# A change to a kernel

A Trainium2 kernel in raw Bass for eight cores. Each change is traced through the code before it is run; then its result is given, and at the end why.

## The inputs

From the reference program:

~~~python
kernel_name = 'mk_recurrent_d1_jaxref_r8_4ffe1e'
~~~

The reference program's inputs, by name, type and shape, before any split over the cores:

~~~text
L0_attn_hidden_states: float32 [1, 1024, 512]
L0_attn_q_a_w: float32 [512, 192]
L0_attn_q_a_norm_w: float32 [192]
L0_attn_q_b_w: float32 [192, 6144]
L0_attn_kv_a_w: float32 [512, 128]
L0_attn_kv_a_norm_w: float32 [64]
L0_attn_kv_b_w: float32 [64, 8192]
L0_attn_o_w: float32 [4096, 512]
L0_attn_idx_wq_w: float32 [512, 2048]
L0_attn_idx_wk_w: float32 [512, 128]
L0_attn_idx_weights_w: float32 [512, 16]
L0_ffn_W_base: float32 [512, 512]
L0_ffn_b_base: float32 [512]
L0_ffn_W_router: float32 [8, 512]
L0_ffn_lora_A: float32 [8, 16, 512]
L0_ffn_lora_B: float32 [8, 512, 16]
~~~

## The kernel

This version passes the check below. Parts that the changes do not touch are left out, as marked.

~~~python
from contextlib import ExitStack
import concourse.bass as bass
from concourse import mybir
F32 = mybir.dt.float32
F32R = mybir.dt.float32r
F16 = mybir.dt.float16
BF16 = mybir.dt.bfloat16
I32 = mybir.dt.int32
U32 = mybir.dt.uint32
ALU = mybir.AluOpType
ACT = mybir.ActivationFunctionType
AX = mybir.AxisListType.X
NCORES = 8
P = 128
S, HID = 1024, 512
NT = S // P
HC = HID // P
H, NOPE, ROPE, VD = 32, 128, 64, 128
QR, KVR = 192, 64
Q2 = QR - P
IH, ID, TOPK = 16, 128, 128
E, R = 8, 16
EPS = 1e-5
ROWS = S // NCORES
NQ, RB = 8, ROWS // 8
ORDER = [0, 7, 1, 6, 2, 5, 3, 4]
HALF = ROWS // 2
NHP = IH // 2
NGRP, GH = 4, 8
NB, BH = 4, 8
BP = BH // 2
TILES = NGRP * NQ
CIW, CRT, CLO = QR, QR + IH, QR + IH + E
NOWN = CLO + E * R
SCALE = float(NOPE + ROPE) ** -0.5
IW_SCALE = float(IH) ** -0.5 * float(ID) ** -0.5
LORA_SCALE = 2.0
FUTURE = -3.0e38
TAKEN = -3.4e38
BAR = -3.2e38
MASKED = -1.0e30
ROUNDS = TOPK // 8
SWAP = [i ^ 1 for i in range(32)]
NBUF = 4
SRING = 6
def extent(b):
    return P * (b + 1)
def block_of(i):
    return ORDER[i % NQ]
def mask_at(b):
    return sum(extent(k) for k in range(b))
def chunks_of(b):
    n = b + 1
    return [(0, n)] if n <= 4 else [(0, (n + 1) // 2), ((n + 1) // 2, n // 2)]
CHUNKS = [(i, b0, nb) for i in range(TILES) for b0, nb in chunks_of(block_of(i))]
FIRST_CHUNK = [min(n for n, c in enumerate(CHUNKS) if c[0] == i) for i in range(TILES)]
LAST_CHUNK = [max(n for n, c in enumerate(CHUNKS) if c[0] == i) for i in range(TILES)]
MASK_PIECES = [(b, lo, min(lo + 512, extent(b))) for b in ORDER for lo in range(0, extent(b), 512)]
MASK_DONE = {b: max(m for m, piece in enumerate(MASK_PIECES) if piece[0] == b) + 1 for b in ORDER}
LATE_BATCHES = (2, 3)
NPAIR = H // 2
ROPE_AFTER = 10
EARLY_PAIRS = 14
def attention_plan():
    chunks = [[n for n, c in enumerate(CHUNKS) if c[0] == i] for i in range(TILES)]
    fill_at = {}
    for k, b in enumerate(LATE_BATCHES):
        for at, what in ((0, "pe"), (2, "c"), (3, "ph")):
            fill_at.setdefault(at + 4 * k, []).append((what, b))
    for k, pair in enumerate(range(EARLY_PAIRS, NPAIR)):
        fill_at.setdefault(5 + 3 * k, []).append(("vo", pair))
    for g in range(NGRP):
        work = [("ot", g)] + [("f", g, j) for j in range(GH // 2) if g < NGRP - 1]
        for at, w in zip((0, 1, 3, 5, 7), work):
            fill_at.setdefault(NQ * (g + 1) + 1 + at, []).append(w)
    def scores(i):
        masks = [("m", m) for m, piece in enumerate(MASK_PIECES) if piece[0] == ORDER[i]] if i < NQ else []
        return [("s", i)] + masks
    plan = [w for k in (0, 1) for i in (0, 1) for w in scores(i) if (w[0] == "m") == k] + fill_at.pop(0)
    for i in range(TILES + 1):
        fill = fill_at.pop(i, [])
        if i < TILES:
            plan += [("t", n) for n in chunks[i]]
        plan += fill[:1]
        if i + 2 < TILES:
            plan += scores(i + 2)
        if i:
            plan += [("av", n) for n in chunks[i - 1]]
        plan += fill[1:]
    for at in sorted(fill_at):
        plan += fill_at[at]
    return plan
PLAN = attention_plan()
RING = ("m", "t", "ot", "vo")
RING_USES = [w for w in PLAN if w[0] in RING]
def build(nc, A):
    with ExitStack() as ctx:
        def sb(name, shape, dt=F32):
            return ctx.enter_context(nc.sbuf_tensor(name, shape, dt))
        def sem(name):
            return ctx.enter_context(nc.semaphore(name))
        ps = ctx.enter_context(nc.psum_tensor("ps", [P, 8, 512], F32))
        xown = sb("xown", [P, HID])
        xoT = sb("xoT", [P, HC, P])
        wearly = sb("wearly", [P, HC * NOWN + 2 * HC * P])
        wown = wearly[:, 0:HC * NOWN].rearrange("p (c n) -> p c n", c=HC)
        ikw = wearly[:, HC * NOWN:HC * (NOWN + P)].rearrange("p (c n) -> p c n", c=HC)
        kvw = wearly[:, HC * (NOWN + P):].rearrange("p (c n) -> p c n", c=HC)
        xreg = sb("xreg", [P, NT * HID])
        treg = sb("treg", [P, HC * S])
        ireg = sb("ireg", [P, HC * IH * ID])
        hreg = sb("hreg", [P, 2, BH * 256])
        pairw = sb("pairw", [P, 2, 2, BP * P])
        Wc = sb("Wc", [P, 2, 2, BP * P])
        Kh = [sb(f"K{k}h", [P, S], F32R) for k in "TF"]
        Kl = [sb(f"K{k}l", [P, S], F32R) for k in "TF"]
        Vhl = sb("Vhl", [P, NT, 2, KVR], F16)
        Qh = sb("Qh", [P, H * P], F32R)
        Ql = sb("Ql", [P, H * P], F32R)
        qT = sb("qT", [P, 2, P])
        acc = sb("acc", [P, S])
        Sm = sb("Sm", [P, 2, S])
        maskb = sb("maskb", [P, S], BF16)
        ident = sb("ident", [P, P])
        Sel = sb("Sel", [P, NQ, P], BF16)
        pj = sb("pj", [P, NOWN])
        qn = sb("qn", [P, QR])
        hwsb = sb("hwsb", [P, E * R])
        hwT = sb("hwT", [P, P])
        ropeC = sb("ropeC", [P, P])
        ropeS = sb("ropeS", [P, P])
        OT = pairw[:, 0, :, :]
        rowpos = sb("rowpos", [P, 3])
        wkcol = sb("wkcol", [P, 3])
        cf, m1, m2 = (sb(n, [P, BP * P]) for n in ("cf", "m1", "m2"))
        small = sb("small", [P, 304])
        den = sb("den", [P, TILES])
        rden = sb("rden", [P, TILES])
        nmax = sb("nmax", [P, TILES])
        top8 = sb("top8", [P, 8])
        xin = xreg[:, :].rearrange("p (t d) -> p t d", t=NT)
        WbT = xreg[:, 0:HC * HID].rearrange("p (c n) -> p c n", c=HC)
        at = HC * HID
        loraB = xreg[:, at:at + HID]; at += HID
        pjk = xreg[:, at:at + NT * P].rearrange("p (t n) -> p t n", t=NT); at += NT * P
        ktab = xreg[:, at:at + NT * ROPE].rearrange("p (t a n) -> p t a n", t=NT, a=2); at += NT * ROPE
        assert at <= NT * HID
        mrep = xreg[:, 0:mask_at(NQ) // 2].bitcast(BF16)
        assert mask_at(NQ) // 2 <= HC * HID + HID
        xnT = treg[:, :].rearrange("p (c s) -> p c s", c=HC)
        Kf = treg[:, 0:4 * 512].rearrange("p (a n) -> p a n", a=4)
        Pr = [treg[:, S:S + 512], treg[:, 0:S]]
        PTh = treg[:, 2 * S:2 * S + NBUF * 256].bitcast(F16).rearrange("p (a n) -> p a n", a=NBUF)
        PTl = treg[:, 3 * S:3 * S + NBUF * 256].bitcast(F16).rearrange("p (a n) -> p a n", a=NBUF)
        iqw = ireg[:, :].rearrange("p (j c n) -> p j c n", j=4, c=HC)
        Wvo = ireg[:, :].rearrange("p (k n) -> p k n", k=NPAIR)
        VOW = 2 * (HID + KVR)
        vow = [ireg[:, HC * IH * ID - (5 - k) * VOW:HC * IH * ID - (4 - k) * VOW] for k in range(5)]
        vow += [hreg[:, :, :].rearrange("p a n -> p (a n)")[:, k * VOW:(k + 1) * VOW] for k in range(3)]
        vow += [xreg[:, HC * HID + HID:HC * HID + HID + VOW]]
        headw = [hreg[:, k, :].rearrange("p (h n) -> p h n", h=BH) for k in range(2)]
        iqh, iql = Qh[:, 0:IH * P], Ql[:, 0:IH * P]
# ... lines 163 to 169 left out
        Sm2 = [Sm[:, 1, 0:512], Sm[:, 0, :]]
        xnown = Sm[:, 1, 0:HID]
        cmask = sb("cmask", [P, P], BF16)
        On = sb("On", [P, NQ, KVR])
        wqb = sb("wqb", [P, QR])
        bias = wearly[:, 0:HID]
        zbuf = wearly[:, HID:2 * HID]
        ebuf = wearly[:, 2 * HID:3 * HID]
        gate = zbuf
        yout = ebuf
        Qv = [q[:, :].rearrange("p (g b h r) -> p g b h r", g=NGRP, b=NQ, h=GH) for q in (Qh, Ql)]
        (s_xo, s_wown, s_ikw, s_kvw, s_const, s_wkcol, s_bias, s_wb) = map(
            sem, "s_xo s_wown s_ikw s_kvw s_const s_wkcol s_bias s_wb".split())
        s_x = [sem(f"s_x{k}") for k in range(4)]
        s_iqw = [sem(f"s_iqw{k}") for k in range(4)]
        s_pairw = [sem(f"s_pairw{k}") for k in range(2)]
        s_headw = [sem(f"s_headw{k}") for k in range(2)]
        s_vow = [sem(f"s_vow{k}") for k in range(len(vow))]
        s_out = sem("s_out")
        (s_init, s_ident, s_keypos, s_bn, s_mv, s_var, s_sd, s_rs, s_xn, s_xna, s_xt, s_xc, s_pj, s_pjc, s_vec, s_pool,
         s_ik, s_ikh, s_ikl, s_iq, s_iqh, s_iql, s_sc, s_relu, s_acc, s_upper, s_index) = map(sem, (
             "s_init s_ident s_keypos s_bn s_mv s_var s_sd s_rs s_xn s_xna s_xt s_xc s_pj s_pjc s_vec s_pool "
             "s_ik s_ikh s_ikl s_iq s_iqh s_iql s_sc s_relu s_acc s_upper s_index").split())
        (s_sq, s_ms, s_rt, s_qn, s_hw, s_logit, s_ex, s_qt, s_qtc, s_ckv, s_ckvc, s_ksq, s_kms, s_krt, s_krec, s_rk, s_lat, s_lat2, s_krope,
         s_vh, s_v, s_kt, s_kth, s_ktf, s_ktl, s_wc, s_wcc, s_c, s_cf, s_ch, s_cl, s_pe, s_rot, s_rope, s_ph, s_pl,
         s_ffn, s_zc, s_z, s_e, s_e1, s_re, s_top, s_mask, s_mrep, s_mrepc) = map(sem, (
             "s_sq s_ms s_rt s_qn s_hw s_logit s_ex s_qt s_qtc s_ckv s_ckvc s_ksq s_kms s_krt s_krec s_rk s_lat s_lat2 s_krope "
             "s_vh s_v s_kt s_kth s_ktf s_ktl s_wc s_wcc s_c s_cf s_ch s_cl s_pe s_rot s_rope s_ph s_pl "
             "s_ffn s_zc s_z s_e s_e1 s_re s_top s_mask s_mrep s_mrepc").split())
        (s_s, s_masked, s_exp, s_pt, s_hi, s_lo, s_av, s_rden, s_on, s_ott, s_ot, s_vo, s_voc, s_f, s_last, s_y) = map(sem, (
            "s_s s_masked s_exp s_pt s_hi s_lo s_av s_rden s_on s_ott s_ot s_vo s_voc s_f s_last s_y").split())
        s_zero = sem("s_zero")
        block = ctx.enter_context(nc.Block())
        WCB = [(2, 3), (4, 5)]
        CB, PB = (6, 6, 7, 7), (7, 1, 7, 7)
        VOB = [7] + [(7, 0, 1)[p % 3] for p in range(NPAIR - 1)]
        FFNB = 0
        KTB = (2, 3, 4, 5)
        SBANK = [slice(2, 3), slice(0, 2)]
        TBANK, OBANK, FBANK, LASTBANK = (4, 5, 6), 3, 7, (0, 1)
        def places(b, part):
            hs = slice((b % 2) * BP, (b % 2) * BP + BP)
            even = slice(0, 64) if part == 0 else slice(64, P)
            odd = slice(64, P) if part == 0 else slice(0, 64)
            return (even, 2 * (b // 2), hs), (odd, 2 * (b // 2) + 1, hs)
        VOW_AT = (0, 1, 2, 3, 4, 8, 5, 6, 7, 2, 3, 4, 5, 6, 7, 8)
        VOW_LOADS = [VOW_AT[:p].count(at) + 1 for p, at in enumerate(VOW_AT)]
        VOW_FREE = [max((k for k in range(p) if VOW_AT[k] == at), default=None) for p, at in enumerate(VOW_AT)]
        IQB = (5, 6, 0, 1)
        LN_GROUPS = ((0, 1), (1, 5), (5, 9))
        LN_ACT = (3, 4, 7, 8)
        UNITS = [(hp, half, lo) for hp in range(NHP) for half, lo in ((0, 0), (1, 0), (1, 512))]
        @block.sync
        def _(sp):
            sp.dma_start(xown[:, :], A["xown"]).then_inc(s_xo, 16)
            sp.dma_start(wown, A["wown"]).then_inc(s_wown, 16)
            xv = A["x"].rearrange("(t p) d -> p t d", p=P)
            def key_rows(k):
                sp.dma_start(xin[:, 2 * k:2 * k + 2, :], xv[:, 2 * k:2 * k + 2, :]).then_inc(s_x[k], 16)
            def index_weights(j):
                sp.dma_start(iqw[:, j], A["iqw"][j]).then_inc(s_iqw[j], 16)
            key_rows(0)
            key_rows(1)
            index_weights(0)
            key_rows(2)
            sp.dma_start(ikw, A["ikw"]).then_inc(s_ikw, 16)
            key_rows(3)
            for dst, src in ((wqb[:, :], A["wq_norm"].partition_broadcast(P)), (ropeC[:, :], A["ropeC"]), (ropeS[:, :], A["ropeS"]),
                             (rowpos[:, :], A["rowpos"])):
                sp.dma_start(dst, src).then_inc(s_const, 16)
            for j in range(1, 4):
                index_weights(j)
            sp.dma_start(kvw, A["kvw"]).then_inc(s_kvw, 16)
            sp.wait_ge(s_init, 2)
            for half in range(2):
                for col in (half, 2):
                    sp.dma_start(wkcol[half * KVR:(half + 1) * KVR, col:col + 1],
                                 A["wkv_norm"].rearrange("(n a) -> n a", a=1)).then_inc(s_wkcol, 16)
            sp.wait_ge(s_xt, NT + 1)
            sp.dma_start(ktab, A["ktab"]).then_inc(s_wb, 16)
            for b in range(2):
                sp.dma_start(headw[b], A["headw"][b]).then_inc(s_headw[b], 16)
                sp.dma_start(pairw[:, b], A["pairw"][b]).then_inc(s_pairw[b], 16)
            sp.dma_start(WbT, A["WbT"]).then_inc(s_wb, 16)
            sp.dma_start(loraB, A["lora_B"]).then_inc(s_wb, 16)
            sp.wait_ge(s_pj, 1)
            sp.dma_start(bias, A["b_base"].partition_broadcast(P)).then_inc(s_bias, 16)
            def vo_weights(p):
                sp.dma_start(vow[VOW_AT[p]], A["vow"][p]).then_inc(s_vow[VOW_AT[p]], 16)
            sp.wait_ge(s_iq, 4)
            for p in range(5):
                vo_weights(p)
            for b in LATE_BATCHES:
                sp.wait_ge(s_wc, b - 1)
                sp.dma_start(headw[b % 2], A["headw"][b]).then_inc(s_headw[b % 2], 16)
            for b in LATE_BATCHES:
                sp.wait_ge(s_pe, b - 1)
                sp.dma_start(pairw[:, b % 2], A["pairw"][b]).then_inc(s_pairw[b % 2], 16)
            sp.wait_ge(s_lat, NT)
            sp.wait_ge(s_krope, 1)
            vo_weights(5)
            sp.wait_ge(s_wc, NB)
            for p in range(6, 9):
                vo_weights(p)
            for p in range(9, NPAIR):
                sp.wait_ge(s_vo, VOW_FREE[p] + 1)
                vo_weights(p)
            for k in range(2):
                sp.wait_ge(s_y, k + 1)
                sp.dma_start(A["out"][:, k * 256:(k + 1) * 256], yout[:, k * 256:(k + 1) * 256]).then_inc(s_out, 16)
            sp.wait_ge(s_out, 32)
        @block.gpsimd
        def _(pool):
            G = nc.gpsimd
            links = [0]
            def link(ins):
                links[0] += 1
                ins.then_inc(s_pool, 1)
                pool.wait_ge(s_pool, links[0])
            G.memset(ident[:, :], 0.0).then_inc(s_init, 1)
            G.memset(wkcol[:, :], 1.0).then_inc(s_init, 1)
            pool.wait_ge(s_init, 1)
            G.affine_select(out=ident[:, :], in_=ident[:, :], compare_op=ALU.not_equal, fill=1.0,
                            base=0, pattern=[[-1, P]], channel_multiplier=1).then_inc(s_ident, 1)
            G.iota(keypos.bitcast(I32), pattern=[[1, S]], base=0, channel_multiplier=0).then_inc(s_keypos, 1)
            G.iota(small[:, 280:288].bitcast(I32), pattern=[[1, E]], base=0, channel_multiplier=0).then_inc(s_keypos, 1)
            pool.wait_ge(s_ident, 1)
            G.tensor_copy(Sel[:, :, :].rearrange("p b (h r) -> p b h r", h=GH),
                          ident[:, :].rearrange("p (b r) -> p b r", b=NQ).unsqueeze(2).broadcast_to([P, NQ, GH, RB])).then_inc(s_init, 1)
            link(G.memset(acc[0:HALF, 512:S], FUTURE))
            G.memset(qT[Q2:P, 1, :], 0.0).then_inc(s_zero, 1)
            pool.wait_ge(s_zero, 1)
            G.memset(Wc[Q2:P, :, 1, :], 0.0).then_inc(s_zero, 1)
            pool.wait_ge(s_zero, 2)
            def low_queries(b, part, full, s_high, s_low):
                pool.wait_ge(s_high, 2 * b + 2)
                for k, (pp, g, hs) in enumerate(places(b, part)):
                    G.tensor_tensor(Qv[1][pp, g, :, hs, :].rearrange("p b h r -> p h b r"),
                                    full[pp, :].rearrange("p (h b r) -> p h b r", h=BP, b=NQ),
                                    Qv[0][pp, g, :, hs, :].bitcast(F32).rearrange("p b h r -> p h b r"), ALU.subtract).then_inc(s_low, 1)
                    pool.wait_ge(s_low, 2 * b + k + 1)
            def rotate(b):
                m2v = m2[:, :].rearrange("p (h n) -> p h n", h=BP)
                pool.wait_ge(s_rot, 2 * b + 2)
                link(G.tensor_tensor(m2v, m2v, ropeS[:, :].unsqueeze(1).broadcast_to([P, BP, P]), ALU.mult))
                G.tensor_tensor(m1[:, :], m1[:, :], m2[:, :], ALU.add).then_inc(s_rope, 1)
                pool.wait_ge(s_rope, b + 1)
            def queries(b):
                rotate(b)
                low_queries(b, 0, cf, s_ch, s_cl)
                low_queries(b, 1, m1, s_ph, s_pl)
            pool.wait_ge(s_ckvc, 2)
            pool.wait_ge(s_index, 1)
            pool.wait_ge(s_wb, 48)
            kp = pjk[:, :, KVR:P].rearrange("p t (i a) -> p t i a", a=2)
            ro = kbuf[:, :, KVR:P].rearrange("p t (i a) -> p t i a", a=2)
            kt4 = kcross.rearrange("p t (i a) -> p t i a", a=2)
            cos, sin = ktab[:, :, 0, :], ktab[:, :, 1, :]
# ... lines 328 to 330 left out
            link(G.tensor_tensor(kt4[:, :, :, 1], kp[:, :, :, 0], sin, ALU.mult))
            G.tensor_tensor(ro[:, :, :, 0], ro[:, :, :, 0], kt4[:, :, :, 0], ALU.subtract)
            G.tensor_tensor(ro[:, :, :, 1], ro[:, :, :, 1], kt4[:, :, :, 1], ALU.add).then_inc(s_krope, 1)
            pool.wait_ge(s_kms, 1)
            pool.wait_ge(s_krec, 1)
            kms, krec, kr = small[:, 216:224], small[:, 232:240], small[:, 200:208]
            link(G.tensor_tensor(kr, krec, krec, ALU.mult))
            link(G.tensor_tensor(kr, kr, kms, ALU.mult))
            link(G.tensor_scalar(kr, kr, -0.5, 1.5, ALU.mult, ALU.add))
            G.tensor_tensor(kr, kr, krec, ALU.mult).then_inc(s_rk, 1)
            pool.wait_ge(s_vh, 1)
            pool.wait_ge(s_lat, NT)
            G.tensor_tensor(Vhl[:, :, 1, :], kbuf[:, :, 0:KVR], Vhl[:, :, 0, :], ALU.subtract).then_inc(s_v, 1)
            pool.wait_ge(s_v, 1)
            queries(0)
            for k in range(4):
                cols = slice((k % 2) * 512, (k % 2) * 512 + 512)
                pool.wait_ge(s_kth, k + 1)
                pool.wait_ge(s_ktf, k + 1)
                G.tensor_tensor(Kl[k // 2][:, cols], Kf[:, k, :], Kh[k // 2][:, cols].bitcast(F32), ALU.subtract).then_inc(s_ktl, 1)
                pool.wait_ge(s_ktl, k + 1)
            pool.wait_ge(s_zc, 1)
            pool.wait_ge(s_bias, 16)
            G.tensor_tensor(zbuf, zbuf, bias, ALU.add).then_inc(s_z, 1)
            pool.wait_ge(s_z, 1)
            queries(1)
            pool.wait_ge(s_e, 1)
            G.tensor_scalar(ebuf, ebuf, 1.0, None, ALU.add).then_inc(s_e1, 1)
            pool.wait_ge(s_e1, 1)
            for b in LATE_BATCHES:
                queries(b)
        @block.scalar
        def _(act):
            def copy(out, in_):
                return nc.scalar.activation(out, in_, ACT.Copy)
            def deviation(k):
                lo, hi = LN_GROUPS[k]
                act.wait_ge(s_var, k + 1)
                nc.scalar.activation(small[:, 32 + lo:32 + hi], small[:, 20 + lo:20 + hi], ACT.Sqrt).then_inc(s_sd, 1)
            def transposed(t):
                act.wait_ge(s_xt, t + 1)
                src = ps[:, t % 2, :].rearrange("p (c n) -> p c n", c=HC)
                copy(xoT[:, :, :] if t == 0 else xnT[:, :, (t - 1) * P:t * P], src).then_inc(s_xc, 1)
            def normed(t, group):
                act.wait_ge(s_rs, group)
                nc.scalar.activation(xin[:, t - 1, :], xin[:, t - 1, :], ACT.Identity, scale=small[:, 128 + t:129 + t],
                                     bias=small[:, 240 + t:241 + t]).then_inc(s_xna, 1)
            def index_queries(j):
                act.wait_ge(s_iq, j + 1)
                copy(iqh[:, j * 512:(j + 1) * 512], ps[:, IQB[j], :]).then_inc(s_iqh, 1)
# ... lines 381 to 411 left out
            def index_heads(lo, hi):
                for u in range(3 * lo, 3 * hi):
                    act.wait_ge(s_sc, u + 1)
                    b = 2 + u % SRING
                    nc.scalar.activation(ps[:, b, :], ps[:, b, :], ACT.Relu).then_inc(s_relu, 1)
# ... lines 417 to 430 left out
            for t in range(NT):
                nc.scalar.activation(ktmp[:, t, :], pjk[:, t, 0:KVR], ACT.Square, accum_out=small[:, 208 + t:209 + t]).then_inc(s_ksq, 1)
            def products(b):
                act.wait_ge(s_wc, b + 1)
                if b >= 2:
                    act.wait_ge(s_c, b - 1)
                copy(Wc[:, b % 2, 0, :], ps[:, WCB[b % 2][0], :]).then_inc(s_wcc, 1)
                for a in range(2):
                    n = BP // 2 * P
                    copy(Wc[0:Q2, b % 2, 1, a * n:(a + 1) * n], ps[a * Q2:(a + 1) * Q2, WCB[b % 2][1], 0:n]).then_inc(s_wcc, 1)
            def high(b, part, full):
                for pp, g, hs in places(b, part):
                    copy(Qv[0][pp, g, :, hs, :].rearrange("p b h r -> p h b r"),
                         full[pp, :].rearrange("p (h b r) -> p h b r", h=BP, b=NQ)).then_inc(s_ch if part == 0 else s_ph, 1)
            def latent_queries(b):
                act.wait_ge(s_c, b + 1)
                if b:
                    act.wait_ge(s_cl, 2 * b)
                copy(cf[:, :], ps[:, CB[b], :]).then_inc(s_cf, 1)
                act.wait_ge(s_cf, b + 1)
                high(b, 0, cf)
            def rope_queries(b):
                act.wait_ge(s_rope, b + 1)
                high(b, 1, m1)
            def whole_and_high_keys(k):
                cols = slice((k % 2) * 512, (k % 2) * 512 + 512)
                scale = wkcol[:, k // 2:k // 2 + 1]
                act.wait_ge(s_kt, k + 1)
                nc.scalar.activation(Kh[k // 2][:, cols], ps[:, KTB[k], :], ACT.Copy, scale=scale).then_inc(s_kth, 1)
                nc.scalar.activation(Kf[:, k, :], ps[:, KTB[k], :], ACT.Copy, scale=scale).then_inc(s_ktf, 1)
            def vo_products(p, bank):
                act.wait_ge(s_vo, p + 1)
                nc.scalar.activation(Wvo[:, p, :], ps[:, bank, :], ACT.Copy, scale=wkcol[:, 2:3]).then_inc(s_voc, 1)
            products(0)
            products(1)
# ... lines 466 to 469 left out
            for t in range(NT):
                nc.scalar.activation(kbuf[:, t, 0:KVR], pjk[:, t, 0:KVR], ACT.Copy, scale=small[:, 200 + t:201 + t]).then_inc(s_lat, 1)
            act.wait_ge(s_lat, NT)
            copy(kbuf[:, :, P:192], kbuf[:, :, 0:KVR]).then_inc(s_lat2, 1)
            copy(Vhl[:, :, 0, :], kbuf[:, :, 0:KVR]).then_inc(s_vh, 1)
            products(2)
            products(3)
# ... lines 477 to 493 left out
            def exp(i):
                act.wait_ge(s_masked, i + 1)
                if i >= 2:
                    act.wait_ge(s_pt, LAST_CHUNK[i - 2] + 1)
                n = extent(block_of(i))
                nc.scalar.activation(Pr[i % 2][:, 0:n], Sm2[i % 2][:, 0:n], ACT.Exp, bias=nmax[:, i:i + 1], scale=-1.0,
                                     accum_out=den[:, i:i + 1]).then_inc(s_exp, 1)
            act.wait_ge(s_ktl, 4)
            use = 0
            for w in PLAN:
# ... lines 504 to 509 left out
                if w[0] not in RING:
                    continue
                bank = TBANK[use % len(TBANK)]
                use += 1
                if w[0] == "m":
                    b, lo, hi = MASK_PIECES[w[1]]
                    act.wait_ge(s_mrep, w[1] + 1)
                    copy(mrep[:, mask_at(b) + lo:mask_at(b) + hi], ps[:, bank, 0:hi - lo]).then_inc(s_mrepc, 1)
                    continue
                if w[0] == "t":
                    n = w[1]
                    i, b0, nb = CHUNKS[n]
                    act.wait_ge(s_pt, n + 1)
                    if n >= NBUF:
                        act.wait_ge(s_av, n - NBUF + 1)
                    copy(PTh[:, n % NBUF, 0:nb * P], ps[:, bank, 0:nb * P]).then_inc(s_hi, 1)
                    if n == LAST_CHUNK[i] and i + 1 < TILES:
                        exp(i + 1)
                elif w[0] == "ot":
                    g = w[1]
                    act.wait_ge(s_ott, g + 1)
                    if g >= 2:
                        act.wait_ge(s_f, GH // 2 * (g - 1))
                    src = ps[:, bank, :].rearrange("p (b h r) -> p b h r", b=NQ // 2, h=GH)
                    dst = OT[:, g % 2].rearrange("p (h b r) -> p b h r", h=GH // 2, b=NQ)
                    for odd in range(2 if g < NGRP - 1 else 1):
                        for k in range(2):
                            copy(dst[k * KVR:(k + 1) * KVR, odd::2], src[odd * KVR:(odd + 1) * KVR, :, k * 4:k * 4 + 4]).then_inc(s_ot, 1)
                else:
                    vo_products(w[1], bank)
        @block.vector
        def _(dve):
            V = nc.vector
            links = [0]
            def link(ins):
                links[0] += 1
                ins.then_inc(s_vec, 1)
                dve.wait_ge(s_vec, links[0])
            def rsqrt_refine(out, x, root, t):
                link(V.reciprocal(t, root))
                link(V.tensor_tensor(out, t, t, ALU.mult))
                link(V.tensor_tensor(out, out, x, ALU.mult))
                link(V.tensor_scalar(out, out, -0.5, 1.5, ALU.mult, ALU.add))
                link(V.tensor_tensor(out, out, t, ALU.mult))
            stats, mv = small[:, 72:126], small[:, 0:18]
            def source(t):
                return xown[:, :] if t == 0 else xin[:, t - 1, :]
            def statistics(lo, hi):
                for t in range(lo, hi):
                    if t == 0:
                        dve.wait_ge(s_xo, 16)
                    else:
                        dve.wait_ge(s_x[(t - 1) // 2], 16)
                    V.bn_stats(stats[:, 6 * t:6 * t + 6], source(t)).then_inc(s_bn, 1)
                for t in range(lo, hi):
                    dve.wait_ge(s_bn, t + 1)
                    V.bn_aggr(mv[:, 2 * t:2 * t + 2], stats[:, 6 * t:6 * t + 6]).then_inc(s_mv, 1)
            def variance(k):
                lo, hi = LN_GROUPS[k]
                dve.wait_ge(s_mv, hi)
                V.tensor_scalar(small[:, 20 + lo:20 + hi], mv.rearrange("p (t a) -> p t a", a=2)[:, lo:hi, 1], EPS, None,
                                ALU.add).then_inc(s_var, 1)
            def deviation(k):
                lo, hi = LN_GROUPS[k]
                dve.wait_ge(s_sd, k + 1)
                dve.wait_ge(s_var, k + 1)
                rsqrt_refine(small[:, 128 + lo:128 + hi], small[:, 20 + lo:20 + hi], small[:, 32 + lo:32 + hi], small[:, 140 + lo:140 + hi])
            def normed(lo, hi):
                for t in range(lo, hi):
                    V.tensor_scalar(xnown if t == 0 else xin[:, t - 1, :], source(t), mv[:, 2 * t:2 * t + 1],
                                    small[:, 128 + t:129 + t], ALU.subtract, ALU.mult).then_inc(s_xn, 1)
            def centre(k):
                lo, hi = LN_GROUPS[k]
                V.scalar_tensor_tensor(small[:, 240 + lo:240 + hi], mv.rearrange("p (t a) -> p t a", a=2)[:, lo:hi, 0], -1.0,
                                       small[:, 128 + lo:128 + hi], ALU.mult, ALU.mult).then_inc(s_rs, 1)
# ... lines 585 to 606 left out
            def index_queries(j):
                cols = slice(j * 512, (j + 1) * 512)
                dve.wait_ge(s_iqh, j + 1)
                V.tensor_tensor(iql[:, cols], ps[:, IQB[j], :], iqh[:, cols].bitcast(F32), ALU.subtract).then_inc(s_iql, 1)
            index_queries(0)
            dve.wait_ge(s_sq, 1)
# ... lines 613 to 621 left out
            link(V.tensor_reduce(small[:, 51:52], lg, AX, ALU.max))
            V.tensor_scalar(small[:, 56:64], lg, small[:, 51:52], None, ALU.subtract).then_inc(s_logit, 1)
            def index_keys(k):
                cols = slice(k * 512, (k + 1) * 512)
                dve.wait_ge(s_ikh, k + 1)
                V.tensor_tensor(ikl[:, cols], ps[:, 3 + k, :], ikh[:, cols].bitcast(F32), ALU.subtract).then_inc(s_ikl, 1)
            index_keys(0)
            dve.wait_ge(s_rt, 1)
# ... lines 630 to 632 left out
            def index_heads(lo, hi):
                for u in range(3 * lo, 3 * hi):
                    hp, half, key = UNITS[u]
                    a = acc2[half][:, key:key + 512]
                    dve.wait_ge(s_relu, u + 1)
                    if u >= 3:
                        dve.wait_ge(s_acc, u - 2)
                    V.scalar_tensor_tensor(a, ps[:, 2 + u % SRING, :], iw[:, half, hp:hp + 1], a, ALU.mult, ALU.add).then_inc(s_acc, 1)
# ... lines 641 to 669 left out
            def rotate(b):
                pe = ps[:, PB[b], :]
                dve.wait_ge(s_pe, b + 1)
                if b:
                    dve.wait_ge(s_pl, 2 * b)
                else:
                    dve.wait_ge(s_krope, 1)
                V.stream_shuffle(m2[:, :], pe, SWAP).then_inc(s_rot, 1)
                V.tensor_tensor(m1[:, :].rearrange("p (h n) -> p h n", h=BP), pe.rearrange("p (h n) -> p h n", h=BP),
                                ropeC[:, :].unsqueeze(1).broadcast_to([P, BP, P]), ALU.mult).then_inc(s_rot, 1)
            for k in range(ROUNDS):
                V.max(top8[:, :], acc[:, :]).then_inc(s_top, 1)
                dve.wait_ge(s_top, 2 * k + 1)
                V.match_replace(acc[:, :], top8[:, :], acc[:, :], TAKEN).then_inc(s_top, 1)
                if k == 3:
                    dve.wait_ge(s_ksq, NT)
                    V.tensor_scalar(small[:, 216:224], small[:, 208:216], 1.0 / KVR, EPS, ALU.mult, ALU.add).then_inc(s_kms, 1)
                if k == 4:
                    dve.wait_ge(s_krt, 1)
# ... lines 689 to 695 left out
            def masked(i):
                b = block_of(i)
                n = extent(b)
                if i < NQ:
                    dve.wait_ge(s_mrepc, MASK_DONE[b])
                dve.wait_ge(s_s, i + 1)
                if i >= 2:
                    dve.wait_ge(s_exp, i - 1)
                src = ps[:, SBANK[i % 2], :].rearrange("p a n -> p (a n)")[:, 0:n]
                V.tensor_tensor_reduce(Sm2[i % 2][:, 0:n], src, mrep[:, mask_at(b):mask_at(b) + n],
                                       -SCALE, 3.0e38, ALU.add, ALU.min, nmax[:, i:i + 1]).then_inc(s_masked, 1)
            def norm(i):
                dve.wait_ge(s_av, LAST_CHUNK[i] + 1)
                V.reciprocal(rden[:, i:i + 1], den[:, i:i + 1]).then_inc(s_rden, 1)
                dve.wait_ge(s_rden, i + 1)
                if i >= NQ:
                    dve.wait_ge(s_ott, i // NQ)
                V.tensor_scalar(On[:, block_of(i), :], ps[:, OBANK, 0:KVR], rden[:, i:i + 1], None,
                                ALU.mult).then_inc(s_on, 1)
            use = 0
            for w in PLAN:
                if w[0] in RING:
                    bank = TBANK[use % len(TBANK)]
                    use += 1
                if w[0] == "pe":
                    rotate(w[1])
                elif w[0] == "s":
                    masked(w[1])
                elif w[0] == "t":
                    n = w[1]
                    i, b0, nb = CHUNKS[n]
                    dve.wait_ge(s_hi, n + 1)
                    V.tensor_tensor(PTl[:, n % NBUF, 0:nb * P], ps[:, bank, 0:nb * P], PTh[:, n % NBUF, 0:nb * P],
                                    ALU.subtract).then_inc(s_lo, 1)
                elif w[0] == "av" and w[1] == LAST_CHUNK[CHUNKS[w[1]][0]]:
                    norm(CHUNKS[w[1]][0])
                elif w[0:2] == ("f", 0):
                    cols = slice(w[2] * P, (w[2] + 1) * P)
                    dve.wait_ge(s_e1, 1)
                    V.reciprocal(ebuf[:, cols], ebuf[:, cols]).then_inc(s_re, 1)
                    dve.wait_ge(s_re, w[2] + 1)
                    link(V.tensor_tensor(gate[:, cols], zbuf[:, cols], ebuf[:, cols], ALU.mult))
            dve.wait_ge(s_ott, NGRP)
            dve.wait_ge(s_f, GH // 2 * (NGRP - 2))
            src = ps[:, bank, :].rearrange("p (b h r) -> p b h r", b=NQ // 2, h=GH)
            dst = OT[:, (NGRP - 1) % 2].rearrange("p (h b r) -> p b h r", h=GH // 2, b=NQ)
            for k in range(2):
                V.tensor_copy(dst[k * KVR:(k + 1) * KVR, 1::2], src[KVR:P, :, k * 4:k * 4 + 4]).then_inc(s_ot, 1)
            dve.wait_ge(s_f, NPAIR - GH // 2)
            link(V.tensor_tensor(yout, ps[:, FBANK, :], gate, ALU.mult))
            link(V.tensor_tensor(yout, yout, xown[:, :], ALU.add))
            for k in range(2):
                cols = slice(k * 256, (k + 1) * 256)
                dve.wait_ge(s_last, k + 1)
                link(V.tensor_tensor(gate[:, cols], ps[:, LASTBANK[k], 0:256], gate[:, cols], ALU.mult))
                V.tensor_tensor(yout[:, cols], yout[:, cols], gate[:, cols], ALU.add).then_inc(s_y, 1)
        @block.tensor
        def _(pe):
            T = nc.tensor
            def mm(out, lhsT, rhs, start=True, stop=True):
                return T.matmul(out, lhsT, rhs, start=start, stop=stop)
            def own_projections():
                pe.wait_ge(s_wown, 16)
                pe.wait_ge(s_xc, 1)
                for c in range(HC):
                    last = mm(ps[:, 2, 0:NOWN], xoT[:, c, :], wown[:, c, :], c == 0, c == HC - 1)
                last.then_inc(s_pj, 1)
            def index_keys(k):
                pe.wait_ge(s_ikw, 16)
                pe.wait_ge(s_xc, 4 * k + 5)
                for c in range(HC):
                    last = mm(ps[:, 3 + k, :], ikw[:, c, :], xnT[:, c, k * 512:(k + 1) * 512], c == 0, c == HC - 1)
                last.then_inc(s_ik, 1)
            def transposes(t):
                if t in LN_ACT:
                    pe.wait_ge(s_xna, LN_ACT.index(t) + 1)
                else:
                    pe.wait_ge(s_xn, sum(k not in LN_ACT for k in range(t + 1)))
                if t >= 2:
                    pe.wait_ge(s_xc, t - 1)
                src = xnown if t == 0 else xin[:, t - 1, :]
                for c in range(HC):
                    last = T.transpose(ps[:, t % 2, c * P:(c + 1) * P], src[:, c * P:(c + 1) * P], ident[:, :])
                last.then_inc(s_xt, 1)
            pe.wait_ge(s_ident, 1)
            def index_queries(j):
                pe.wait_ge(s_iqw[j], 16)
                pe.wait_ge(s_xc, NT + 1 if j >= 2 else 1)
                out = ps[:, IQB[j], :].rearrange("p (n a h r) -> p n h a r", n=2, a=2, h=2)
                for k in range(4):
                    for c in range(HC):
                        last = mm(out[:, k // 2, k % 2], iqw[:, j, c, k * P:(k + 1) * P], xoT[:, c, :], c == 0, c == HC - 1)
                last.then_inc(s_iq, 1)
# ... lines 789 to 798 left out
            def index_heads(lo, hi):
                for u in range(3 * lo, 3 * hi):
                    hp, half, key = UNITS[u]
                    pe.wait_ge(s_iql, max(hp // 2 + 1, 2))
                    pe.wait_ge(s_ikl, 2 if u else 1)
                    if u == 0:
                        pe.wait_ge(s_pjc, 1)
# ... lines 806 to 810 left out
                    mm(out, iql[:, q], ikh[:, keys], False, False)
                    mm(out, iqh[:, q], ikl[:, keys], False, True).then_inc(s_sc, 1)
            index_queries(2)
            index_queries(3)
# ... lines 815 to 831 left out
            def products(b):
# ... lines 833 to 843 left out
                last.then_inc(s_wc, 1)
            def project(bank, w):
                for p in range(BP):
                    cols = slice(p * P, (p + 1) * P)
                    mm(ps[:, bank, cols], w[:, 0, cols], qT[:, 0, :], True, False)
                    last = mm(ps[:, bank, cols], w[:, 1, cols], qT[:, 1, :], False, True)
                return last
            def rope_queries(b):
                pe.wait_ge(s_pairw[b % 2], 16 * (b // 2 + 1))
                if b == 1:
                    pe.wait_ge(s_ckvc, 2)
                elif b == 2:
                    pe.wait_ge(s_voc, EARLY_PAIRS)
                elif b == 3:
                    pe.wait_ge(s_cf, 3)
                project(PB[b], pairw[:, b % 2]).then_inc(s_pe, 1)
            def latent_queries(b):
                pe.wait_ge(s_wcc, 3 * (b + 1))
                if b == 1:
                    pe.wait_ge(s_cf, 1)
                elif b:
                    pe.wait_ge(s_rot, 2 * b + 2)
                project(CB[b], Wc[:, b % 2]).then_inc(s_c, 1)
            def vo_products(p, bank):
                w = vow[VOW_AT[p]]
                pe.wait_ge(s_vow[VOW_AT[p]], 16 * VOW_LOADS[p])
                for k in range(2):
                    last = mm(ps[k * KVR:(k + 1) * KVR, bank, :], w[:, 2 * HID + k * KVR:2 * HID + (k + 1) * KVR], w[:, k * HID:(k + 1) * HID])
                last.then_inc(s_vo, 1)
            def early_vo_products(lo, hi):
                for p in range(lo, hi):
                    if VOB[p] in VOB[:p]:
                        pe.wait_ge(s_voc, max(k for k in range(p) if VOB[k] == VOB[p]) + 1)
                    elif VOB[p] == FFNB:
                        pe.wait_ge(s_zc, 1)
                    else:
                        pe.wait_ge(s_rot, 4 if p else 2)
                    vo_products(p, VOB[p])
            products(0)
# ... lines 883 to 894 left out
            for k in range(4):
                for t in range(4):
                    tile = (k % 2) * 4 + t
                    lo = 0 if k < 2 else KVR
                    last = T.transpose(ps[:, KTB[k], t * P:(t + 1) * P], kbuf[:, tile, lo:lo + P], ident[:, :])
                last.then_inc(s_kt, 1)
            pe.wait_ge(s_wb, 48)
            pe.wait_ge(s_ckvc, 1)
            for c in range(HC):
                mm(ps[:, FFNB, :], xoT[:, c, :], WbT[:, c, :], c == 0, False)
            mm(ps[:, FFNB, :], hwT[:, :], loraB, False, True).then_inc(s_ffn, 1)
            early_vo_products(1, EARLY_PAIRS)
            pe.wait_ge(s_init, 3)
            pe.wait_ge(s_ktf, 4)
            pe.wait_ge(s_zc, 1)
            pe.wait_ge(s_cf, 2)
            pe.wait_ge(s_rot, 4)
            def ring_free(use):
                if use < len(TBANK):
                    return
                w = RING_USES[use - len(TBANK)]
                if w[0] == "m":
                    pe.wait_ge(s_mrepc, w[1] + 1)
                elif w[0] == "t":
                    pe.wait_ge(s_lo, w[1] + 1)
                elif w[0] == "ot":
                    pe.wait_ge(s_ot, 4 * w[1] + 4)
                else:
                    pe.wait_ge(s_voc, w[1] + 1)
            use = 0
            for w in PLAN:
                if w[0] in RING:
                    ring_free(use)
                    bank = TBANK[use % len(TBANK)]
                    use += 1
                if w[0] == "m":
                    b, lo, hi = MASK_PIECES[w[1]]
                    pe.wait_ge(s_mask, 1 if hi <= 512 else 2)
                    mm(ps[:, bank, 0:hi - lo], Sel[:, b, :], maskb[:, lo:hi]).then_inc(s_mrep, 1)
                elif w[0] == "pe":
                    rope_queries(w[1])
                elif w[0] == "c":
                    latent_queries(w[1])
                elif w[0] == "ph":
                    continue
                elif w[0] == "s":
                    i = w[1]
                    if i == 0:
# ... lines 943 to 946 left out
                    if i == 1:
                        pe.wait_ge(s_voc, EARLY_PAIRS)
                    if i == 2 * NQ:
                        pe.wait_ge(s_cl, 2 * NB)
                        pe.wait_ge(s_pl, 2 * NB)
                    if i >= 2:
                        pe.wait_ge(s_masked, i - 1)
                    g, b = i // NQ, block_of(i)
                    n = extent(b)
                    q = slice((g * NQ + b) * P, (g * NQ + b + 1) * P)
                    for lo in range(0, n, 512):
                        hi = min(lo + 512, n)
                        out = ps[:, SBANK[i % 2].start + lo // 512, 0:hi - lo]
                        mm(out, Qh[:, q], Kh[g % 2][:, lo:hi], True, False)
                        mm(out, Ql[:, q], Kh[g % 2][:, lo:hi], False, False)
                        last = mm(out, Qh[:, q], Kl[g % 2][:, lo:hi], False, True)
                    last.then_inc(s_s, 1)
                elif w[0] == "t":
                    n = w[1]
                    i, b0, nb = CHUNKS[n]
                    pe.wait_ge(s_exp, i + 1)
                    for k in range(nb):
                        last = T.transpose(ps[:, bank, k * P:(k + 1) * P], Pr[i % 2][:, (b0 + k) * P:(b0 + k + 1) * P], ident[:, :])
                    last.then_inc(s_pt, 1)
                elif w[0] == "av":
                    n = w[1]
                    i, b0, nb = CHUNKS[n]
                    pe.wait_ge(s_lo, n + 1)
                    if i:
                        pe.wait_ge(s_on, i)
                    out = ps[:, OBANK, 0:KVR]
                    for k in range(nb):
                        first, final = b0 + k == 0, b0 + k == block_of(i)
                        mm(out, PTh[:, n % NBUF, k * P:(k + 1) * P], Vhl[:, b0 + k, 0, :], first, False)
                        mm(out, PTh[:, n % NBUF, k * P:(k + 1) * P], Vhl[:, b0 + k, 1, :], False, False)
                        last = mm(out, PTl[:, n % NBUF, k * P:(k + 1) * P], Vhl[:, b0 + k, 0, :], False, final)
                    last.then_inc(s_av, 1)
                elif w[0] == "ot":
                    g = w[1]
                    pe.wait_ge(s_on, NQ * (g + 1))
                    for k in range(NQ // 2):
                        last = T.transpose(ps[:, bank, k * P:(k + 1) * P], On[:, 2 * k:2 * k + 2, :].rearrange("p b d -> p (b d)"), ident[:, :])
                    last.then_inc(s_ott, 1)
                elif w[0] == "vo":
                    vo_products(w[1], bank)
                else:
                    _, g, j = w
                    pair = g * GH // 2 + j
                    pe.wait_ge(s_voc, pair + 1)
                    pe.wait_ge(s_ot, 4 * g + 4)
                    mm(ps[:, FBANK, :], OT[:, g % 2, j * P:(j + 1) * P], Wvo[:, pair, :], pair == 0, pair == NPAIR - GH // 2 - 1).then_inc(s_f, 1)
            pe.wait_ge(s_ot, 4 * NGRP)
            pe.wait_ge(s_masked, TILES)
            for k in range(2):
                for j in range(GH // 2):
                    last = mm(ps[:, LASTBANK[k], 0:256], OT[:, (NGRP - 1) % 2, j * P:(j + 1) * P],
                              Wvo[:, NPAIR - GH // 2 + j, k * 256:(k + 1) * 256], j == 0, j == GH // 2 - 1)
                last.then_inc(s_last, 1)
def kernel(**inputs):
    import numpy as np
    import concourse.bacc as bacc
    from concourse.bass_utils import run_bass_kernel_spmd as run
    f = {k.replace("L0_", ""): np.asarray(v) for k, v in inputs.items()}
    x = f["attn_hidden_states"].reshape(S, HID)
    qb = f["attn_q_b_w"].reshape(QR, H, NOPE + ROPE)
    kvb = f["attn_kv_b_w"].reshape(KVR, H, NOPE + VD)
    def by_chunk(w):
        return w.reshape(HC, P, -1).transpose(1, 0, 2)
    headw = np.concatenate([qb[:, :, :NOPE].transpose(2, 1, 0), kvb[:, :, :NOPE].transpose(2, 1, 0)], axis=2)
    headw = headw.reshape(P, NB, BH, QR + KVR).transpose(1, 0, 2, 3)
    qpe = qb[:, :, NOPE:].reshape(QR, H // 2, 2, ROPE)[:, :, ::-1].reshape(QR, NB, BP * P).transpose(1, 0, 2)
    pairw = np.zeros((NB, P, 2, BP * P), np.float32)
    pairw[:, :, 0], pairw[:, :Q2, 1] = qpe[:, :P], qpe[:, P:]
    inv = (np.float32(1.0) / np.float32(10000.0) ** (np.arange(0, ROPE, 2, dtype=np.float32) / np.float32(ROPE))).astype(np.float32)
    ang = np.arange(S, dtype=np.float32)[:, None] * inv[None, :]
    cos, sin = np.cos(ang).astype(np.float32), np.sin(ang).astype(np.float32)
    ropeC = np.tile(np.repeat(cos.T, 2, axis=0), (2, 1))
    ropeS = np.tile(np.stack([-sin.T, sin.T], axis=1).reshape(ROPE, S), (2, 1))
    order = [16 * (g // 2) + 2 * k + g % 2 for g in range(NGRP) for k in range(GH)]
    pairs = np.array(order).reshape(NGRP, 2, GH // 2).transpose(0, 2, 1).reshape(NPAIR, 2)
    ow = f["attn_o_w"].reshape(H, VD, HID)[pairs].transpose(0, 2, 1, 3).reshape(NPAIR, VD, 2 * HID)
    kvbv = kvb[:, :, NOPE:].transpose(1, 2, 0)[pairs].transpose(0, 2, 1, 3).reshape(NPAIR, VD, 2 * KVR)
    vow = np.concatenate([ow, kvbv], axis=2)
    shared = {
# ... lines 1031 to 1047 left out
    aps = {name: nc.dram_tensor(f"in_{name}", a.shape, mybir.dt.from_np(a.dtype), kind="ExternalInput").ap()
           for name, a in {**shared, **own[0]}.items()}
    aps["out"] = nc.dram_tensor("out_0", (ROWS, HID), F32, kind="ExternalOutput").ap()
# ... lines 1051 to 1057 left out
~~~

## The check

Each version is built for the chip and then run in the instruction-level simulator with its race detector on. The run must end, and the outputs must be finite and agree with the reference within bounds. A version can fail by a data race, a semaphore race, a deadlock, NaN or inf, wrong values, a read of memory that it has not written, or a refusal by the build. The simulator fills memory that was never written with NaN and refuses most reads of bytes that still belong to an earlier tile.

## Change 1, to the kernel above

~~~diff
--- before.py
+++ after.py
@@ -61,6 +61,8 @@
 NPAIR = H // 2
 ROPE_AFTER = 10
 EARLY_PAIRS = 14
+NWVOH = 6
+SPLIT_PAIRS = NPAIR - GH // 2
 def attention_plan():
     chunks = [[n for n, c in enumerate(CHUNKS) if c[0] == i] for i in range(TILES)]
     fill_at = {}
@@ -108,8 +110,10 @@
         kvw = wearly[:, HC * (NOWN + P):].rearrange("p (c n) -> p c n", c=HC)
         xreg = sb("xreg", [P, NT * HID])
         treg = sb("treg", [P, HC * S])
+        ireg_at = nc.sbuf_base
         ireg = sb("ireg", [P, HC * IH * ID])
         hreg = sb("hreg", [P, 2, BH * 256])
+        pairw_at = nc.sbuf_base
         pairw = sb("pairw", [P, 2, 2, BP * P])
         Wc = sb("Wc", [P, 2, 2, BP * P])
         Kh = [sb(f"K{k}h", [P, S], F32R) for k in "TF"]
@@ -130,11 +134,15 @@
         ropeC = sb("ropeC", [P, P])
         ropeS = sb("ropeS", [P, P])
         OT = pairw[:, 0, :, :]
+        OTh, OTl = (nc.alloc_sbuf_tensor_at(f"OT{n}", [P, 2, BP * P], F32R, offset=pairw_at + k * 2 * BP * P * 4)
+                    for k, n in enumerate("hl"))
+        Wvol = nc.alloc_sbuf_tensor_at("Wvol", [P, NPAIR, HID], F32R, offset=ireg_at)
         rowpos = sb("rowpos", [P, 3])
         wkcol = sb("wkcol", [P, 3])
         cf, m1, m2 = (sb(n, [P, BP * P]) for n in ("cf", "m1", "m2"))
         small = sb("small", [P, 304])
         den = sb("den", [P, TILES])
+        Wvoh = sb("Wvoh", [P, NWVOH, HID], F32R)
         rden = sb("rden", [P, TILES])
         nmax = sb("nmax", [P, TILES])
         top8 = sb("top8", [P, 8])
@@ -199,6 +207,7 @@
         (s_s, s_masked, s_exp, s_pt, s_hi, s_lo, s_av, s_rden, s_on, s_ott, s_ot, s_vo, s_voc, s_f, s_last, s_y) = map(sem, (
             "s_s s_masked s_exp s_pt s_hi s_lo s_av s_rden s_on s_ott s_ot s_vo s_voc s_f s_last s_y").split())
         s_zero = sem("s_zero")
+        (s_otl, s_wvoh, s_wvol) = map(sem, "s_otl s_wvoh s_wvol".split())
         block = ctx.enter_context(nc.Block())
         WCB = [(2, 3), (4, 5)]
         CB, PB = (6, 6, 7, 7), (7, 1, 7, 7)
@@ -357,8 +366,20 @@
             pool.wait_ge(s_e, 1)
             G.tensor_scalar(ebuf, ebuf, 1.0, None, ALU.add).then_inc(s_e1, 1)
             pool.wait_ge(s_e1, 1)
-            for b in LATE_BATCHES:
-                queries(b)
+            def split_output_weights(lo, hi):
+                for p in range(lo, hi):
+                    pool.wait_ge(s_voc, p + 1)
+                    if p >= NWVOH:
+                        pool.wait_ge(s_f, p - NWVOH + 1)
+                    G.tensor_copy(Wvoh[:, p % NWVOH, :], Wvo[:, p, :]).then_inc(s_wvoh, 1)
+                    pool.wait_ge(s_wvoh, p + 1)
+                    G.tensor_tensor(Wvol[:, p, :], Wvo[:, p, :], Wvoh[:, p % NWVOH, :].bitcast(F32),
+                                    ALU.subtract).then_inc(s_wvol, 1)
+                    pool.wait_ge(s_wvol, p + 1)
+            queries(LATE_BATCHES[0])
+            split_output_weights(0, GH // 2)
+            queries(LATE_BATCHES[1])
+            split_output_weights(GH // 2, SPLIT_PAIRS)
         @block.scalar
         def _(act):
             def copy(out, in_):
@@ -531,7 +552,7 @@
                     if g >= 2:
                         act.wait_ge(s_f, GH // 2 * (g - 1))
                     src = ps[:, bank, :].rearrange("p (b h r) -> p b h r", b=NQ // 2, h=GH)
-                    dst = OT[:, g % 2].rearrange("p (h b r) -> p b h r", h=GH // 2, b=NQ)
+                    dst = (OTh if g < NGRP - 1 else OT)[:, g % 2].rearrange("p (h b r) -> p b h r", h=GH // 2, b=NQ)
                     for odd in range(2 if g < NGRP - 1 else 1):
                         for k in range(2):
                             copy(dst[k * KVR:(k + 1) * KVR, odd::2], src[odd * KVR:(odd + 1) * KVR, :, k * 4:k * 4 + 4]).then_inc(s_ot, 1)
@@ -729,6 +750,16 @@
                                     ALU.subtract).then_inc(s_lo, 1)
                 elif w[0] == "av" and w[1] == LAST_CHUNK[CHUNKS[w[1]][0]]:
                     norm(CHUNKS[w[1]][0])
+                elif w[0] == "ot" and w[1] < NGRP - 1:
+                    g = w[1]
+                    src = ps[:, bank, :].rearrange("p (b h r) -> p b h r", b=NQ // 2, h=GH)
+                    low, high = (o[:, g % 2].rearrange("p (h b r) -> p b h r", h=GH // 2, b=NQ) for o in (OTl, OTh))
+                    for odd in range(2):
+                        for k in range(2):
+                            pp, blocks = slice(k * KVR, (k + 1) * KVR), slice(odd, NQ, 2)
+                            dve.wait_ge(s_ot, 4 * g + 2 * odd + 2)
+                            V.tensor_tensor(low[pp, blocks], src[odd * KVR:(odd + 1) * KVR, :, k * 4:k * 4 + 4],
+                                            high[pp, blocks].bitcast(F32), ALU.subtract).then_inc(s_otl, 1)
                 elif w[0:2] == ("f", 0):
                     cols = slice(w[2] * P, (w[2] + 1) * P)
                     dve.wait_ge(s_e1, 1)
@@ -918,7 +949,7 @@
                 elif w[0] == "t":
                     pe.wait_ge(s_lo, w[1] + 1)
                 elif w[0] == "ot":
-                    pe.wait_ge(s_ot, 4 * w[1] + 4)
+                    pe.wait_ge(s_otl, 4 * w[1] + 4)
                 else:
                     pe.wait_ge(s_voc, w[1] + 1)
             use = 0
@@ -992,9 +1023,13 @@
                 else:
                     _, g, j = w
                     pair = g * GH // 2 + j
-                    pe.wait_ge(s_voc, pair + 1)
-                    pe.wait_ge(s_ot, 4 * g + 4)
-                    mm(ps[:, FBANK, :], OT[:, g % 2, j * P:(j + 1) * P], Wvo[:, pair, :], pair == 0, pair == NPAIR - GH // 2 - 1).then_inc(s_f, 1)
+                    pe.wait_ge(s_wvol, pair + 1)
+                    pe.wait_ge(s_otl, 4 * g + 4)
+                    oh, ol = (o[:, g % 2, j * P:(j + 1) * P] for o in (OTh, OTl))
+                    wh, wl = Wvoh[:, pair % NWVOH, :], Wvol[:, pair, :]
+                    mm(ps[:, FBANK, :], oh, wh, pair == 0, False)
+                    mm(ps[:, FBANK, :], ol, wh, False, False)
+                    mm(ps[:, FBANK, :], oh, wl, False, pair == SPLIT_PAIRS - 1).then_inc(s_f, 1)
             pe.wait_ge(s_ot, 4 * NGRP)
             pe.wait_ge(s_masked, TILES)
             for k in range(2):
~~~

### Trace

1. The hunks in order:
 - Constants `NWVOH = 6` and `SPLIT_PAIRS` = 16 − 4 = 12.
 - `ireg_at` and `pairw_at` record `nc.sbuf_base` before the two allocations.
 - `OTh`, `OTl` (F32R [128,2,512]) are laid over `pairw`; `Wvol` (F32R [128,16,512]) is laid over `ireg`.
 - `Wvoh` (F32R [128,6,512]) is new space.
 - Semaphores `s_otl`, `s_wvoh`, `s_wvol`.
 - Pool: `split_output_weights(0,4)` between `queries(2)` and `queries(3)`, then (4,12).
 - ACT: the "ot" destination becomes `OTh` for g<3.
 - DVE: a new "ot" branch writes `OTl`.
 - PE: `ring_free` waits on `s_otl`; each "f" entry becomes three F32R matmuls.

2. Space, in bytes per partition.
 - xown 2048, xoT 2048, wearly 2400×4 = 9600, xreg 16384, treg 16384, ireg 32768, hreg 16384: 95616.
 - pairw 8192, Wc 8192, Kh 8192, Kl 8192, Vhl 2048, Qh and Ql 32768: 163200.
 - qT 1024, acc 4096, Sm 8192, maskb 2048, ident 512, Sel 2048, pj 1376, qn 768, hwsb and hwT 1024, ropeC and ropeS 1024: 185312.
 - The two 12-byte columns (64 if padded), cf/m1/m2 6144, small 1216, den/rden/nmax 384, top8 32, cmask 512, On 2048, wqb 768: 196480.
 - With Wvoh at 12288 the sum is 208768. The Trainium skill's SBUF page gives about 208 KiB usable, so about 4,000 remain. Lines 163 to 169 are left out and might allocate; the names used from there (`keypos`, `kbuf`, `kcross`) are used as views. The printed sum fits.

3. Do the overlays land right? `pairw` is 2·2·512·4 = 8192 bytes; `OTh` takes its first 4096, exactly the old `OT = pairw[:, 0]`, and `OTl` takes `pairw[:, 1]`. `Wvol` is 32768 bytes with row p at p·2048, the same as `Wvo[:, p]`. This takes `nc.sbuf_base` as the next free address; preceding sizes are multiples of 32, so no padding intervenes.

4. `OTl` now lies on weights of batches 1 and 3. Can DVE write it before batch 3 is read? `("pe", 3)` is at plan step 4; `("ot", 0)` is at step 9. DVE's first write follows `dve.wait_ge(s_ot, 2)`, ACT's copy follows `s_ott`, and that increment is on a PE instruction behind the projections. Matmuls complete in program order. The DMA into that half was awaited by `pe.wait_ge(s_pairw[b % 2], ...)`. Ordered.

5. DVE's new reads. For g=0: odd=0 waits `s_ot` 2, odd=1 waits 4. ACT's four increments run (odd,k) = (0,0),(0,1),(1,0),(1,1), so 2 means both halves of the even blocks are written, and 4 the odd ones. g=2 waits 10 and 12; 8 stood after g=1. The g=3 increments shared by ACT and DVE come later and exceed all of these waits. The counts match.

6. Do ACT and DVE collide in that PSUM bank? With odd=0 DVE reads partitions 0 to 63 while ACT may still read 64 to 127 for odd=1. The Trainium skill's PSUM page says collisions are per bank × 32-partition quadrant and that different quadrants run clean. For odd=1 DVE has waited for all four ACT copies. Reuse of the bank waits `s_otl` 4g+4, hence both readers. `("ot", 3)` is the last ring use, so its missing `s_otl` count is never awaited.

7. Is the subtraction legal? One input is PSUM, the other SBUF `high[pp, blocks]`; there is one tensor input from PSUM and only one SBUF input, so the two-quadrant hang does not apply. Shapes are [64,4,4,16] on all three, three free dimensions each. Output is SBUF.

8. Reuse of the OT slots. At g=2 ACT waits `s_f` 4, and `s_f` rises only on the third matmul of a pair, so PE has finished group 0 reads of both `OTh` and `OTl`. DVE's rewrite of `OTl` slot 0 follows ACT's `s_ot` 10. DVE's old reads of `OTh` slot 0 precede `s_otl` 4, which PE waited for. At g=3 `OT` slot 1 waits `s_f` 8, the same chain. These close transitively.

9. Pool split. p=0: waits `s_voc` 1, copies `Wvo[0]` to slot 0, waits `s_wvoh` 1, then subtracts in place over `Wvo[0]` with identical addressing. p=6: slot 0 again, waits `s_f` 1, pair 0 consumed. p=11: slot 5, waits `s_f` 6, pairs 0 to 5 consumed. "f" entries run in ascending pair order at steps 10,12,14,16,18,…,32. The ring holds.

10. Does a weight DMA land on a split row? `vow[0..4]` start at elements 2432, 3584, 4736, 5888, 7040 of `ireg`. Pair 9 reloads slot 2 at 4736, while `Wvo[8]` ends at 4608. Pair 10 uses 5888 and up, with `Wvo[9]` ending at 5120; pair 11 uses 7040 and up, with `Wvo[10]` ending at 5632. Row p is written only after the product p, and no later load covers rows 0 to 11. Rows 12 to 15 stay plain fp32 for the final matmuls, which still read `Wvo` and `OT`.

11. Deadlock, Pool side. `split(0,4)` needs `s_voc` 4; PE makes early pairs before the plan and waits `s_voc` 14 at i==1. ACT's early copies sit in unprinted lines, but `s_voc` must reach 14 for the plan to proceed. `queries(3)` thus is delayed, never dependent on "f". `split(4..)` comes after `queries(3)`; p=6 needs pair 0, which needs `s_wvol` 1 and `s_otl` 4. At i=16 PE needs `s_cl` and `s_pl` 8, all from `queries(3)`, before any `s_f` wait. No cycle.

12. Deadlock, DVE side. At step 9 DVE waits for ACT's "ot", which waits for PE's transposes, which wait `s_on` 8 from `norm(7)` at step 8, earlier on DVE. ACT's `exp(i+1)` ahead of "ot" needs `masked(i+1)`, issued a step earlier. At g=2, `s_f` 4 comes from step 16, before step 25. Nothing loops.

13. Removed PE waits. `s_voc` is implied by Pool's wait before `s_wvol`; `s_ot` by DVE's wait 4g+4 before `s_otl`. Pairs 12 to 15 are covered by the i==1 wait and by ring reuse of pairs 14 and 15.

14. Accumulation in bank 7: `start` only on pair 0's first matmul, the rest add, stop on pair 11's third. Earlier bank-7 readers, `rotate(3)` on DVE and the `cf` copy on ACT, precede `s_otl` 4 through DVE's own order and through `s_ot`. High·high + low·high + high·low drops only the low·low product, so values remain close. Every F32R matmul operand has a writer under an F32R name: ACT, DVE or Pool.

15. Forecast. No fault was found on printed lines. The riskiest new access is Pool's in-place `Wvol` write together with the six-slot `Wvoh` ring, closed by `pool.wait_ge(s_f, p - NWVOH + 1)` and `pe.wait_ge(s_wvol, pair + 1)`. Residual doubt is the 4 KiB space margin and the builder's treatment of the overlays. A pass is expected.

Verdict before the run: it passes the check (chance of passing: 80 in 100).

### Result

The version passed the check. It also gave the right result on a Trainium2 chip.

## Why change 1 passed

A near version failed with a data race:

~~~text
PsumBankConflict: PSUM bank conflict (core 0): DVE READ(ps) and the earlier Activation READ(ps) both use PSUM bank 6, partitions 0-31, and nothing orders them: the earlier instruction is Activation instruction #175 and engine DVE is only synchronized with Activation instructions through #174.
Prior Instruction I-657 : ACT Activation out=[dt.float32r@OTh_49_set+65536:[[1024, 64], [32, 4], [128, 4], [1, 16]]] in=[dt.float32@ps_set+3136:[[4096, 64], [128, 4], [1, 64]], 0, 1, 0] func=ActivationFunctionType.Copy  update:S[s_ot]++1
[cut]
~~~

From that version to this one:

~~~diff
--- before.py
+++ after.py
@@ -758,5 +758,5 @@
                         for k in range(2):
                             pp, blocks = slice(k * KVR, (k + 1) * KVR), slice(odd, NQ, 2)
-                            dve.wait_ge(s_ot, 4 * g + 2 * odd + k + 1)
+                            dve.wait_ge(s_ot, 4 * g + 2 * odd + 2)
                             V.tensor_tensor(low[pp, blocks], src[odd * KVR:(odd + 1) * KVR, :, k * 4:k * 4 + 4],
                                             high[pp, blocks].bitcast(F32), ALU.subtract).then_inc(s_otl, 1)
~~~

The riskiest place is PSUM. ACT and DVE now both read the transposed-output bank. For one `odd`, both values of `k` take the same partitions, `src[odd * KVR:(odd + 1) * KVR, :, ...]`; `k` changes only columns and the destination half. So for `odd=0`, DVE's first read must follow both ACT copies. `dve.wait_ge(s_ot, 4 * g + 2 * odd + 2)` ensures this: with g=0 it waits for 2, then 4.

The near version waited for `4 * g + 2 * odd + k + 1`, which is 1 at g=0, odd=0, k=0. Its message names the ACT copy whose input is `ps_set+3136`. As 3136 = 6·512 + 64, that is bank 6, column 64, so `k=1`; its output at `OTh` + 65536 is partition 64. That is the second copy, #175, while DVE was synchronized only through #174. The data read from `OTh` was ready, but the bank was still in use.

The rule is in the message and on the Trainium skill's PSUM page: two engines may not access one bank × 32-partition quadrant at once, two reads included. The remaining overlap, DVE on 0 to 63 against ACT on 64 to 127, touches different quadrants. Bank reuse waits for `s_otl`, and `Wvoh` slots wait for `s_f`.

The trace in hindsight. The forecast was right, and step 6 decided it: it tied DVE's reads to the quadrants of ACT's remaining copies. One step is false. Step 2, "cmask 512": a BF16 [128,128] tensor takes 256 bytes per partition, so the running sum is 196224, the total 208512 and the remainder about 4,300. The pass settles the doubts over the space margin, where lines 163 to 169 were left out, and over the overlays at `nc.sbuf_base` in step 3. Step 11 rested on left-out lines for ACT's early `s_voc` increments.

To carry over. When a second engine starts reading a PSUM bank beside an existing reader, check that its wait covers every earlier access to the same quadrants of that bank, and not only the write of the data it consumes.
